# A change to a kernel

A Trainium2 kernel in Tile for eight cores. Each change is traced through the code before it is run; then its result is given, and at the end why.

## The inputs

From the reference program:

~~~python
kernel_name = 'mk_seq_postln_d1_jaxref_r4_dea2df'
~~~

The reference program's inputs, by name, type and shape, before any split over the cores:

~~~text
L0_attn_x: bfloat16 [4, 1024, 256]
L0_attn_norm1_w: bfloat16 [256]
L0_attn_Wx: bfloat16 [256, 256]
L0_attn_Wy: bfloat16 [256, 256]
L0_attn_conv_w: bfloat16 [4, 256]
L0_attn_conv_b: bfloat16 [256]
L0_attn_Wi: bfloat16 [256, 256]
L0_attn_Wa: bfloat16 [256, 256]
L0_attn_lam: bfloat16 [256]
L0_attn_Wo: bfloat16 [256, 256]
L0_attn_norm2_w: bfloat16 [256]
L0_attn_Wg: bfloat16 [256, 1024]
L0_attn_Wu: bfloat16 [256, 1024]
L0_attn_Wd: bfloat16 [1024, 256]
L0_ffn_W1: bfloat16 [256, 1024]
L0_ffn_b1: bfloat16 [1024]
L0_ffn_W2: bfloat16 [1024, 256]
L0_ffn_b2: bfloat16 [256]
~~~

## The kernel

This version passes the check below.

~~~python
import concourse.bass as bass
import concourse.tile as tile
from concourse import mybir
from concourse.libnrt import PhysicalAddress, get_dma_mask_from_physical, logical_to_physical_core_id
from concourse.masks import make_identity
F32 = mybir.dt.float32
BF = mybir.dt.bfloat16
ALU = mybir.AluOpType
ACT = mybir.ActivationFunctionType
AX = mybir.AxisListType
ENG = mybir.EngineType
EPS_RMS = 1e-6
EPS_LN = 1e-5
NWARM = 9
GROUPS = [list(range(8))]
def input_shard_spec():
    return {"L0_attn_x": (("core_a", "core_b"), None, None)}
class K:
    pass
def kernel(tc, ins, outs):
    nc = tc.nc
    with (
        tc.tile_pool(name="cst", bufs=1) as cst,
        tc.tile_pool(name="sb", bufs=2) as sb,
        tc.tile_pool(name="ps", bufs=1, space=bass.MemoryType.PSUM) as ps,
    ):
        recv = [cst.tile([128, 8, 6], F32, name=f"recv{c}") for c in range(2)]
        outg = [cst.tile([128, 8, 256], BF, name=f"outg{t}") for t in range(4)]
        with tc.collective(
            replica_groups=GROUPS,
            shared_outs=[r[:] for r in recv] + [o[:] for o in outg],
            sems=6,
        ) as cc:
            with tc.manual_schedule(engines={ENG.PE, ENG.Activation, ENG.Pool, ENG.SP, ENG.DVE}):
                body(tc, nc, ins, outs, cst, sb, ps, cc, recv, outg)
def body(tc, nc, ins, outs, cst, sb, ps, cc, recv, outg):
    V, S, G, T = nc.vector, nc.scalar, nc.gpsimd, nc.tensor
    out = outs[0]
    x = ins["L0_attn_x"]
    xh = cst.tile([36, 2, 256], BF, name="xh")
    V.memset(xh[:].bitcast(F32), 0.0)
    zero = cst.tile([128, 512], BF, name="zero")
    V.memset(zero[:].bitcast(F32), 0.0)
    xall = cst.tile([128, 8, 256], BF, name="xall")
    xv = x[0].rearrange("(n p) d -> p n d", p=128)
    nc.sync.dma_start(out=xall[:, 0:4, :], in_=xv[:, 0:4, :])
    veca = cst.tile([14, 128], BF, name="veca")
    vecb = cst.tile([10, 128], BF, name="vecb")
    def load_vec(eng, t, r0, nm):
        eng.dma_start(out=t, in_=ins[nm].rearrange("(k p) -> k p", p=128))
    S.preload_act_table(ACT.Sqrt)
    S.dma_start(out=veca[6:14, :], in_=ins["L0_attn_conv_w"].rearrange("t (k p) -> (t k) p", p=128))
    load_vec(S, veca[0:2, :], 0, "L0_attn_norm1_w")
    pidS = nc.scalar.partition_id()
    load_vec(S, veca[2:4, :], 0, "L0_attn_conv_b")
    load_vec(S, veca[4:6, :], 0, "L0_attn_lam")
    xseg = x[0].rearrange("(s r) d -> s r d", r=256)
    nc.sync.dma_start(out=xh[32:36, :, :], in_=x[0].rearrange("(s r) d -> r s d", r=256)[252:256, 1:3, :])
    nc.sync.dma_start(out=xh[0:4, 1, :], in_=xseg[0, 252:256, :])
    W = {}
    def load_w(key, name):
        w = ins[name]
        t = cst.tile([128, w.shape[0] // 128, w.shape[1]], BF, name="w_" + key)
        nc.sync.dma_start(out=t[:], in_=w.rearrange("(k p) n -> p k n", p=128))
        W[key] = t
    load_w("x", "L0_attn_Wx")
    nc.sync.dma_start(out=xall[:, 4:8, :], in_=xv[:, 4:8, :])
    load_w("y", "L0_attn_Wy")
    load_w("a", "L0_attn_Wa")
    load_w("i", "L0_attn_Wi")
    load_w("o", "L0_attn_Wo")
    load_w("g", "L0_attn_Wg")
    load_w("u", "L0_attn_Wu")
    load_vec(nc.sync, vecb[0:2, :], 0, "L0_attn_norm2_w")
    load_vec(nc.sync, vecb[2:10, :], 0, "L0_ffn_b1")
    b2bc = cst.tile([128, 256], BF, name="b2bc")
    nc.sync.dma_start(out=b2bc[:], in_=ins["L0_ffn_b2"].rearrange("(o n) -> o n", o=1).broadcast_to([128, 256]))
    load_w("d", "L0_attn_Wd")
    load_w("1", "L0_ffn_W1")
    load_w("2", "L0_ffn_W2")
    nhalf = cst.tile([128, 2], F32, name="nhalf")
    V.memset(nhalf[:], -0.5)
    epsr = cst.tile([128, 1], F32, name="epsr")
    V.memset(epsr[:], EPS_RMS)
    epsl = cst.tile([128, 1], F32, name="epsl")
    V.memset(epsl[:], EPS_LN)
    ms1 = [cst.tile([128, 3], F32, name=f"ms1{c}") for c in range(2)]
    V.memset(ms1[0][:], 1.0)
    hsel = cst.tile([128, 2], F32, name="hsel")
    V.memset(hsel[:, 0:1], 0.0)
    V.memset(hsel[:, 1:2], 1.0)
    ident = cst.tile([128, 128], BF, name="ident")
    make_identity(nc, ident[:])
    pidV = nc.vector.partition_id()
    half = pidV % 2
    pair = pidV // 2
    halfS = pidS % 2
    ones = cst.tile([128, 128], BF, name="ones")
    V.memset(ones[:], 1.0)
    hf = cst.tile([128, 1], F32, name="hf")
    V.tensor_copy(out=hf[:], in_=hsel[:, bass.ds(half, 1)])
    def mm_tile(nm, shape=(128, 2, 256)):
        return ps.tile(list(shape), F32, name=nm, tag="mm", bufs=4)
    def tok_tile(nm):
        return ps.tile([128, 2, 256], F32, name=nm, tag="tok", bufs=2)
    def tp_tile(nm, w=256):
        return [ps.tile([128, w], BF, name=nm, tag="tp", bufs=2) for _ in range(2)]
    wtile = [tok_tile("warm")]
    def warm(n, w=512):
        for i in range(n):
            T.matmul(wtile[0][:].rearrange("p a b -> p (a b)")[:, 0:w], lhsT=zero[:, 0:128], rhs=zero[:, 0:w], start=True, stop=True)
    warm(5)
    pidT = nc.tensor.partition_id()
    halfT = pidT % 2
    C = [K(), K()]
    for c in range(2):
        C[c].xtT = [xall[:, bass.ds(halfT * 2 + (4 * c + n), 1), :].rearrange("p a b -> p (a b)") for n in range(2)]
        C[c].xt = [xall[:, bass.ds(half * 2 + (4 * c + n), 1), :].rearrange("p a b -> p (a b)") for n in range(2)]
        C[c].xtS = [xall[:, bass.ds(halfS * 2 + (4 * c + n), 1), :].rearrange("p a b -> p (a b)") for n in range(2)]
    def stats(c):
        k = C[c]
        junk = sb.tile([128, 2, 256], BF, name="junk")
        v = c
        V.tensor_tensor_reduce(out=junk[:, v, :], in0=k.xt[v], in1=k.xt[v], scale=1.0 / 256, scalar=0.0,
                               op0=ALU.mult, op1=ALU.add, accum_out=ms1[c][:, v : v + 1])
        if c == 0:
            junkh = sb.tile([36, 256], BF, name="junkh")
            S.activation(out=junkh[:], in_=xhS, func=ACT.Square, scale=1.0 / 16, accum_out=ms1[c][0:36, 2:3])
        a = 1 - c
        S.activation(out=junk[:, a, :], in_=k.xtS[a], func=ACT.Square, scale=1.0 / 16, accum_out=ms1[c][:, a : a + 1])
    xhS = xh[:, bass.ds(halfS, 1), :].rearrange("p a b -> p (a b)")
    xhT = xh[:, bass.ds(halfT, 1), :].rearrange("p a b -> p (a b)")
    dgh = cst.tile([36, 36], BF, name="dgh")
    def diag1(c):
        k = C[c]
        k.dr = sb.tile([128, 2, 128], BF, name="dr")
        for n in range(2):
            V.tensor_scalar(out=k.dr[:, n, :], in0=ident[:], scalar1=k.r1[:, n : n + 1], scalar2=None, op0=ALU.mult)
        if c == 0:
            V.tensor_scalar(out=dgh[:], in0=ident[0:36, 0:36], scalar1=k.r1[0:36, 2:3], scalar2=None, op0=ALU.mult)
    def rstd1(c):
        k = C[c]
        if c == 0:
            k.sd = sb.tile([128, 3], F32, name="sd")
            S.activation(out=k.sd[:], in_=ms1[c][:], func=ACT.Sqrt, bias=epsr[:])
            k.r1 = sb.tile([128, 3], F32, name="rs1")
            V.reciprocal(out=k.r1[:], in_=k.sd[:])
        else:
            k.r1 = rstd_of(ms1[c][:, 0:2], EPS_RMS, 2, "1")
        diag1(c)
    def rb_mm(c):
        k = C[c]
        b = 32 * c
        k.rb = mm_tile("rb", (128, 260))
        for n in range(2):
            T.matmul(k.rb[:, 4 + n * 128 : 132 + n * 128], lhsT=ones[:], rhs=k.dr[:, n, :], start=True, stop=True)
        T.matmul(k.rb[:, 0:4], lhsT=ones[b : b + 4, :], rhs=dgh[b : b + 4, b : b + 4], start=True, stop=True)
    def rbs_(c):
        k = C[c]
        k.rbs = sb.tile([128, 260], F32, name="rbs")
        V.tensor_copy(out=k.rbs[:], in_=k.rb[:])
    def tp1(c):
        k = C[c]
        tp = tp_tile("tp1", 292)
        b = 32 * c
        for kk in range(2):
            fs = slice(kk * 128, kk * 128 + 128)
            T.transpose(tp[kk][:, 0:36], xhT[:, fs], ident[0:36, 0:36])
            for n in range(2):
                T.transpose(tp[kk][:, b + 4 + n * 128 : b + 4 + n * 128 + 128], k.xtT[n][:, fs], ident[:])
        k.tp = [t[:, b : b + 260] for t in tp]
    def vecs_a():
        vf = cst.tile([128, 14], F32, name="vfa")
        vps = ps.tile([128, 14], BF, name="vpsa", tag="mm", bufs=4)
        T.transpose(vps[:], veca[:], ident[0:14, 0:14])
        return vf, vps
    def tT(c):
        k = C[c]
        k.tT = sb.tile([128, 2, 260], BF, name="tT")
        for kk in range(2):
            V.tensor_scalar(out=k.tT[:, kk, :], in0=k.tp[kk], scalar1=n1w[:, kk : kk + 1], scalar2=None, op0=ALU.mult)
    def wx(c):
        k = C[c]
        k.xps = []
        for e in range(2):
            p = mm_tile("xps", (128, 260))
            for kk in range(2):
                T.matmul(p[:], lhsT=W["x"][:, kk, e * 128 : e * 128 + 128], rhs=k.tT[:, kk, :], start=kk == 0, stop=kk == 1)
            k.xps.append(p)
    def xev(c):
        k = C[c]
        k.xs = sb.tile([128, 2, 260], F32, name="xs")
        for e in range(2):
            V.tensor_copy(out=k.xs[:, e, :], in_=k.xps[e][:])
    def xb(c, e):
        k = C[c]
        if e == 0:
            k.xb = sb.tile([128, 2, 260], BF, name="xb")
        if c == 0:
            V.tensor_tensor(out=k.xb[:, e, :], in0=k.xs[:, e, :], in1=k.rb[:], op=ALU.mult)
        else:
            V.tensor_tensor(out=k.xb[:, e, :], in0=k.xps[e][:], in1=k.rbs[:], op=ALU.mult)
    def conv(c):
        k = C[c]
        k.cps = []
        for e in range(2):
            p = mm_tile("cps", (128, 256))
            for t in range(4):
                T.matmul(p[:], lhsT=dg[:, e, t, :], rhs=k.xb[:, e, t + 1 : t + 257], start=t == 0, stop=t == 3)
            k.cps.append(p)
    def proj(w, rhs, nm, alloc=None):
        p = (alloc or mm_tile)(nm)
        for e in range(2):
            for kk in range(2):
                T.matmul(p[:, e, :], lhsT=W[w][:, kk, e * 128 : e * 128 + 128], rhs=rhs(kk), start=kk == 0, stop=kk == 1)
        return p
    main = slice(4, 260)
    def y_mm(c):
        k = C[c]
        k.yp = proj("y", lambda kk: k.tT[:, kk, main], "yp", tok_tile if c == 0 else mm_tile)
    def xc_(c, es=(0, 1)):
        k = C[c]
        if 0 in es:
            k.xc = sb.tile([128, 2, 256], BF, name="xc")
        for e in es:
            if c == 0 and e == 1:
                S.activation(out=k.xc[:, e, :], in_=k.cps[e][:], func=ACT.Identity, bias=cb[:, e : e + 1])
                continue
            V.tensor_scalar(out=k.xc[:, e, :], in0=k.cps[e][:], scalar1=cb[:, e : e + 1], scalar2=None, op0=ALU.add)
    def zr_mm(c):
        k = C[c]
        k.zr = []
        for e in range(2):
            p = mm_tile("zr", (128, 256))
            for kk in range(2):
                T.matmul(p[:], lhsT=W["a"][:, kk, e * 128 : e * 128 + 128], rhs=k.xc[:, kk, :], start=kk == 0, stop=kk == 1)
            k.zr.append(p)
    def zi_mm(c):
        k = C[c]
        k.zi = proj("i", lambda kk: k.xc[:, kk, :], "zi")
    def y_evac0():
        k = C[0]
        k.y = sb.tile([128, 2, 256], BF, name="y")
        V.tensor_tensor(out=k.y[:], in0=k.yp[:], in1=k.rbs[:, main].unsqueeze(1).broadcast_to([128, 2, 256]), op=ALU.mult)
    def q0():
        k = C[0]
        y2 = sb.tile([128, 2, 256], BF, name="y2")
        G.tensor_tensor(out=y2[:], in0=k.y[:], in1=k.y[:], op=ALU.mult)
        G.tensor_scalar(out=y2[:], in0=y2[:], scalar1=0.044715, scalar2=1.0, op0=ALU.mult, op1=ALU.add)
        k.q = sb.tile([128, 2, 256], BF, name="q")
        G.tensor_tensor(out=k.q[:], in0=y2[:], in1=k.y[:], op=ALU.mult)
    def act_tr(c):
        k = C[c]
        k.tr = sb.tile([128, 2, 256], F32, name="tr")
        k.ti = sb.tile([128, 2, 256], BF, name="ti")
        k.a = sb.tile([128, 2, 256], F32, name="a")
        k.sm = sb.tile([128, 2], F32, name="sm")
        for e in range(2):
            if c == 0:
                S.activation(out=k.tr[:, e, :], in_=k.zr[e][:], func=ACT.Tanh, scale=0.5)
            else:
                S.activation(out=k.tr[:, e, :], in_=k.zr[e][:], func=ACT.Tanh, scale=0.5, accum_out=k.sm[:, e : e + 1])
    def act_a(c, e):
        k = C[c]
        S.activation(out=k.a[:, e, :], in_=k.tr[:, e, :], func=ACT.Exp, scale=sp4[:, e : e + 1], bias=sp4[:, e : e + 1])
    def act_ti(c):
        k = C[c]
        S.activation(out=k.ti[:], in_=k.zi[:], func=ACT.Tanh, scale=0.5)
    def parg1():
        k = C[1]
        k.parg = sb.tile([128, 2], F32, name="parg")
        V.scalar_tensor_tensor(out=k.parg[:], in0=k.sm[:], scalar=256.0, in1=sp4[:], op0=ALU.add, op1=ALU.mult)
    def pexp1():
        S.activation(out=C[1].snd[:, 4:6], in_=C[1].parg[:], func=ACT.Exp)
    def m_sq(c, e, eng=None):
        k = C[c]
        if e == 0:
            k.m = sb.tile([128, 2, 256], F32, name="m")
        if eng is not None:
            eng.tensor_tensor(out=k.m[:, e, :], in0=k.a[:, e, :], in1=k.a[:, e, :], op=ALU.mult)
        else:
            V.scalar_tensor_tensor(out=k.m[:, e, :], in0=k.a[:, e, :], scalar=1.0, in1=k.a[:, e, :], op0=ALU.mult, op1=ALU.mult)
    def m_fix(c):
        k = C[c]
        V.tensor_scalar(out=k.m[:], in0=k.m[:], scalar1=1.0, scalar2=-1e-12, op0=ALU.subtract, op1=ALU.min)
    def dve_u(c):
        k = C[c]
        k.u = sb.tile([128, 2, 256], BF, name="u")
        V.scalar_tensor_tensor(out=k.u[:], in0=k.ti[:], scalar=1.0, in1=k.xc[:], op0=ALU.add, op1=ALU.mult)
    def act_sqrt(c):
        k = C[c]
        k.s = sb.tile([128, 2, 256], BF, name="s")
        for e in range(2):
            S.activation(out=k.s[:, e, :], in_=k.m[:, e, :], func=ACT.Sqrt, scale=-0.25)
    def scan_(c):
        k = C[c]
        k.b = sb.tile([128, 2, 256], BF, name="b")
        k.hl = sb.tile([128, 2, 256], F32, name="hl")
        for e in range(2):
            V.tensor_tensor(out=k.b[:, e, :], in0=k.s[:, e, :], in1=k.u[:, e, :], op=ALU.mult)
        for e in range(2):
            V.tensor_tensor_scan(out=k.hl[:, e, :], data0=k.a[:, e, :], data1=k.b[:, e, :], initial=0.0, op0=ALU.mult, op1=ALU.add)
        V.tensor_copy(out=k.snd[:, 0:2], in_=k.hl[:, :, 255])
        inc = cc.remote_dma_broadcast_einops(recv[c][:], k.snd[:], remote_sem=cc.sems[c], repeat="R p f -> S p R f")
        cc.wait_inc(cc.sems[c], inc, acquire=[recv[c][:]])
    def carry(c):
        k = C[c]
        rv = recv[c][:].rearrange("p (b h) f -> p b (h f)", h=2)[:, bass.ds(pair, 1), :].rearrange("p a f -> p (a f)")
        k.cv = sb.tile([128, 2], F32, name="carry")
        V.tensor_scalar(out=k.cv[:], in0=rv[:, 0:2], scalar1=hf[:], scalar2=None, op0=ALU.mult)
    def rescan(c, n, w=128):
        k = C[c]
        if n == 0:
            k.hs = sb.tile([128, 2, 256], BF, name="hs")
            k.hy = sb.tile([128, 2, 256], BF, name="hy")
        lo = n * w
        sl = slice(lo, lo + w)
        for e in range(2):
            init = k.cv[:, e : e + 1] if n == 0 else k.hs[:, e, lo - 1 : lo]
            V.tensor_tensor_scan(out=k.hs[:, e, sl], data0=k.a[:, e, sl], data1=k.b[:, e, sl], initial=init, op0=ALU.mult, op1=ALU.add)
        V.tensor_tensor(out=k.hy[:, :, sl], in0=k.hs[:, :, sl], in1=k.w[:, :, sl], op=ALU.mult)
    def carry1():
        k = C[1]
        rv = recv[1][:].rearrange("p (b h) f -> p b (h f)", h=2)[:, bass.ds(pair, 1), :].rearrange("p a f -> p (a f)")
        LA, PA, HB = rv[:, 0:2], rv[:, 4:6], rv[:, 8:10]
        sel = sb.tile([128, 2, 2], F32, name="sel")
        V.tensor_tensor(out=sel[:, 1, :], in0=PA, in1=HB, op=ALU.mult)
        V.tensor_copy(out=sel[:, 0, :], in_=HB)
        V.tensor_tensor(out=sel[:, 1, :], in0=sel[:, 1, :], in1=LA, op=ALU.add)
        cv = sel[:, bass.ds(half, 1), :].rearrange("p a f -> p (a f)")
        k.cv = cv
    def th0():
        k = C[0]
        k.th = sb.tile([128, 2, 256], BF, name="th")
        S.activation(out=k.th[:], in_=k.q[:], func=ACT.Tanh, scale=0.7978845608028654)
    def w0():
        k = C[0]
        k.w = sb.tile([128, 2, 256], BF, name="wy")
        G.tensor_scalar(out=k.th[:], in0=k.th[:], scalar1=0.5, scalar2=0.5, op0=ALU.mult, op1=ALU.add)
        for n in range(2):
            sl = slice(n * 128, n * 128 + 128)
            G.tensor_tensor(out=k.w[:, :, sl], in0=k.th[:, :, sl], in1=k.y[:, :, sl], op=ALU.mult)
    def y_evac1():
        k = C[1]
        k.yr = sb.tile([128, 2, 256], F32, name="yr")
        S.activation(out=k.yr[:], in_=k.yp[:], func=ACT.Copy)
    def y_scale1():
        k = C[1]
        k.y = sb.tile([128, 2, 256], BF, name="y")
        G.tensor_tensor(out=k.y[:], in0=k.yr[:], in1=k.rbs[:, main].unsqueeze(1).broadcast_to([128, 2, 256]), op=ALU.mult)
    def yg1():
        k = C[1]
        k.w = sb.tile([128, 2, 256], BF, name="wy")
        S.activation(out=k.w[:], in_=k.y[:], func=ACT.Gelu_apprx_tanh)
    def hfin0():
        V.tensor_copy(out=C[1].snd[:, 2:4], in_=C[0].hs[:, :, 255])
    def rstd_of(ms, eps, w, nm):
        ve = sb.tile([128, w], F32, name="ve" + nm)
        r = sb.tile([128, w], F32, name="rs" + nm)
        G.tensor_scalar(out=ve[:], in0=ms, scalar1=eps, scalar2=None, op0=ALU.add)
        G.tensor_tensor(out=r[:], in0=ve[:], in1=nhalf[:, 0:w], op=ALU.pow)
        return r
    def mix(c, n, p, last):
        k = C[c]
        sl = slice(n * 128, n * 128 + 128)
        for kk in range(2):
            T.matmul(p, lhsT=k.hy[:, kk, sl], rhs=W["o"][:, kk, :], start=False, stop=last and kk == 1)
    def wo(c, n):
        k = C[c]
        if n == 0:
            k.h1 = {}
            k.ms2 = sb.tile([128, 2], F32, name="ms2")
        tag, nb = ("tok", 2) if c == 0 else ("mm", 4)
        k.h1[n] = ps.tile([128, 256], F32, name="h1", tag=tag, bufs=nb)[:]
        p = k.h1[n]
        T.matmul(p, lhsT=ident[:], rhs=k.xtT[n], start=True, stop=False)
        mix(c, n, p, True)
        junk = sb.tile([128, 256], BF, name="junk2")
        S.activation(out=junk[:], in_=p, func=ACT.Square, scale=1.0 / 16, accum_out=k.ms2[:, n : n + 1])
    def un(c, n):
        k = C[c]
        if n == 0:
            k.un = sb.tile([128, 2, 256], BF, name="un")
            k.tp2 = tp_tile("tp2", 256)
        r = rstd_of(k.ms2[:, n : n + 1], EPS_RMS, 1, "2")
        if n == 0 or c == 0:
            V.tensor_scalar(out=k.un[:, n, :], in0=k.h1[n], scalar1=r[:], scalar2=None, op0=ALU.mult)
        else:
            S.activation(out=k.un[:, n, :], in_=k.h1[n], func=ACT.Copy, scale=r[:])
        for kk in range(2):
            T.transpose(k.tp2[kk][:, n * 128 : n * 128 + 128], k.un[:, n, kk * 128 : kk * 128 + 128], ident[:])
    def uT(c):
        k = C[c]
        k.uT = sb.tile([128, 2, 256], BF, name="uT")
        for kk in range(2):
            if c == 0:
                V.tensor_scalar(out=k.uT[:, kk, :], in0=k.tp2[kk][:], scalar1=n2w[:, kk : kk + 1], scalar2=None, op0=ALU.mult)
            else:
                S.activation(out=k.uT[:, kk, :], in_=k.tp2[kk][:], func=ACT.Copy, scale=n2w[:, kk : kk + 1])
    def gu_mm(c, jj):
        k = C[c]
        if jj == 0:
            k.act = sb.tile([128, 8, 256], BF, name="act")
        k.g = mm_tile("gp")
        k.u = mm_tile("up")
        for wt, p in (("g", k.g), ("u", k.u)):
            for j in range(2):
                J = (jj * 2 + j) * 128
                for kk in range(2):
                    T.matmul(p[:, j, :], lhsT=W[wt][:, kk, J : J + 128], rhs=k.uT[:, kk, :], start=kk == 0, stop=kk == 1)
    def gu_act(c, jj):
        k = C[c]
        gg = sb.tile([128, 2, 256], BF, name="gg", bufs=3)
        S.activation(out=gg[:], in_=k.g[:], func=ACT.Gelu_apprx_tanh)
        V.tensor_tensor(out=k.act[:, jj * 2 : jj * 2 + 2, :], in0=k.u[:], in1=gg[:], op=ALU.mult)
    def gu(c, jj):
        gu_mm(c, jj)
        gu_act(c, jj)
    def ln_stats(src, n, mv):
        st = sb.tile([128, 6], F32, name="st")
        V.bn_stats(out=st[:], in_=src)
        V.bn_aggr(out=mv[:, n, :], in_=st[:])
    def r0(c, n):
        k = C[c]
        if n == 0:
            k.h1s = sb.tile([128, 2, 256], F32, name="h1s")
            k.r0 = sb.tile([128, 2, 256], BF, name="r0")
        S.activation(out=k.h1s[:, n, :], in_=k.h1[n], func=ACT.Copy)
        G.tensor_tensor(out=k.r0[:, n, :], in0=k.h1s[:, n, :], in1=k.xtG[n], op=ALU.add)
    def down(c, n, lo=0, hi=8):
        k = C[c]
        if lo == 0:
            if n == 0:
                k.r1p = {}
            k.r1p[n] = ps.tile([128, 256], F32, name="r1p", tag="tok", bufs=2)
        for j in range(lo, hi):
            T.matmul(k.r1p[n][:], lhsT=k.act[:, j, n * 128 : n * 128 + 128], rhs=W["d"][:, j, :], start=j == 0, stop=False)
        if hi == 8:
            T.matmul(k.r1p[n][:], lhsT=ident[:], rhs=k.r0[:, n, :], start=False, stop=True)
    def ln1(c, n):
        k = C[c]
        if n == 0:
            k.mv1 = sb.tile([128, 2, 2], F32, name="mv")
            k.x1 = sb.tile([128, 2, 256], BF, name="x1")
            k.r3 = {}
        ln_stats(k.r1p[n][:], n, k.mv1)
        k.r3[n] = rstd_of(k.mv1[:, n, 1:2], EPS_LN, 1, "3") if c == 0 else sd_act(k.mv1[:, n, 1:2], "3")
    def sd_act(ms, nm):
        sd = sb.tile([128, 1], F32, name="sd" + nm)
        S.activation(out=sd[:], in_=ms, func=ACT.Sqrt, bias=epsl[:])
        return sd
    def recip(d, n):
        r = sb.tile([128, 1], F32, name="rrec", bufs=4)
        V.reciprocal(out=r[:], in_=d[n][:])
        d[n] = r
    def x1n(c, n):
        k = C[c]
        V.tensor_scalar(out=k.x1[:, n, :], in0=k.r1p[n][:], scalar1=k.mv1[:, n, 0:1], scalar2=k.r3[n][:], op0=ALU.subtract, op1=ALU.mult)
    def x1tp(c, n):
        k = C[c]
        if n == 0:
            k.x1b = sb.tile([128, 2, 256], BF, name="x1b")
        G.tensor_tensor(out=k.x1b[:, n, :], in0=k.x1[:, n, :], in1=b2bc[:], op=ALU.add)
        if n == 0:
            k.tp3 = tp_tile("tp3", 256)
        for kk in range(2):
            T.transpose(k.tp3[kk][:, n * 128 : n * 128 + 128], k.x1[:, n, kk * 128 : kk * 128 + 128], ident[:])
    def x1T(c):
        k = C[c]
        k.x1T = sb.tile([128, 2, 256], BF, name="x1T")
        V.tensor_copy(out=k.x1T[:, 0, :], in_=k.tp3[0][:])
        S.activation(out=k.x1T[:, 1, :], in_=k.tp3[1][:], func=ACT.Copy)
    def w1(c, jj):
        k = C[c]
        if jj == 0:
            k.h = sb.tile([128, 8, 256], BF, name="h")
        p = mm_tile("hp")
        for j in range(2):
            J = (jj * 2 + j) * 128
            for kk in range(2):
                T.matmul(p[:, j, :], lhsT=W["1"][:, kk, J : J + 128], rhs=k.x1T[:, kk, :], start=kk == 0, stop=kk == 1)
        for j in range(2):
            a = jj * 2 + j
            if (c == 0 and jj >= 2) or (c == 1 and jj != 3):
                S.activation(out=k.h[:, a, :], in_=p[:, j, :], func=ACT.Relu, bias=b1[:, a : a + 1])
            else:
                V.tensor_scalar(out=k.h[:, a, :], in0=p[:, j, :], scalar1=b1[:, a : a + 1], scalar2=0.0, op0=ALU.add, op1=ALU.max)
    def w2(c, n, lo=0, hi=8):
        k = C[c]
        if lo == 0:
            if n == 0:
                k.op = {}
                k.mv2 = sb.tile([128, 2, 2], F32, name="mv2")
            tag, nb = ("tok", 2) if c == 0 else ("mm", 4)
            k.op[n] = ps.tile([128, 256], F32, name="op", tag=tag, bufs=nb)
        p = k.op[n]
        for j in range(lo, hi):
            T.matmul(p[:], lhsT=k.h[:, j, n * 128 : n * 128 + 128], rhs=W["2"][:, j, :], start=j == 0, stop=False)
        if hi == 8:
            T.matmul(p[:], lhsT=ident[:], rhs=k.x1b[:, n, :], start=False, stop=True)
    def ln2(c, n):
        k = C[c]
        if n == 0:
            k.r4 = {}
        ln_stats(k.op[n][:], n, k.mv2)
        k.r4[n] = rstd_of(k.mv2[:, n, 1:2], EPS_LN, 1, "4") if c == 0 else sd_act(k.mv2[:, n, 1:2], "4")
    def fin(c, n):
        k = C[c]
        t = 2 * c + n
        o = sb.tile([128, 256], BF, name="o", bufs=4)
        V.tensor_scalar(out=o[:], in0=k.op[n][:], scalar1=k.mv2[:, n, 0:1], scalar2=k.r4[n][:], op0=ALU.subtract, op1=ALU.mult)
        send_to_rank0(t, o)
    def send_to_rank0(t, o):
        cs = cc.sems[2 + t]
        for arm in tc.SwitchCoreId([ENG.Pool], n=512):
            me = arm.logical % 8
            phys = [
                logical_to_physical_core_id(arm.logical - me + r, arm.node_id_4, trn_type="TRN2") for r in range(8)
            ]
            masks = [get_dma_mask_from_physical(p, phys[0]) for p in phys]
            pa = PhysicalAddress.from_phys(phys[0])
            if me == 0:
                G.tensor_copy(out=outg[t][:, 0, :], in_=o[:])
                cc.wait_inc(cs, sum(bin(m).count("1") for m in masks[1:]), acquire=[outg[t][:]])
                continue
            cc.remote_dma(
                outg[t][:, me, :],
                o[:],
                remote_sem=cs,
                pid=pa.pnc,
                routing_id=pa.rid,
                dma_engine_mask=masks[me],
            )
    def store(c, n):
        t = 2 * c + n
        ov = out.rearrange("b (c h n p) d -> c n p b h d", c=2, h=2, n=2)[c, n]
        og = outg[t][:].rearrange("p (b h) d -> p b h d", h=2)
        for h in range(2):
            nc.sync.dma_start(out=ov[:, :, h, :], in_=og[:, :, h, :])
    for c in range(2):
        C[c].snd = cst.tile([128, 6], F32, name=f"snd{c}")
        V.memset(C[c].snd[:], 0.0)
    stats(0)
    vfa, vpsa = vecs_a()
    n1w, cb, lam = vfa[:, 0:2], vfa[:, 2:4], vfa[:, 4:6]
    V.tensor_copy(out=vfa[:], in_=vpsa[:])
    tp1(0)
    warm(1)
    tT(0)
    rstd1(0)
    spl = cst.tile([128, 2], F32, name="spl")
    S.activation(out=spl[:], in_=lam, func=ACT.Softplus)
    S.preload_act_table(ACT.Exp)
    dg = cst.tile([128, 2, 4, 128], BF, name="dg")
    cw = vfa[:, 6:14].rearrange("p (t e) -> p e t", e=2)
    for e in range(2):
        G.tensor_tensor(
            out=dg[:, e, :, :],
            in0=ident[:].unsqueeze(1).broadcast_to([128, 4, 128]),
            in1=cw[:, e, :].unsqueeze(2).broadcast_to([128, 4, 128]),
            op=ALU.mult,
        )
    pidG = nc.gpsimd.partition_id()
    halfG = pidG % 2
    for c in range(2):
        C[c].xtG = [xall[:, bass.ds(halfG * 2 + (4 * c + n), 1), :].rearrange("p a b -> p (a b)") for n in range(2)]
    wx(0)
    rb_mm(0)
    xev(0)
    xb(0, 0)
    xb(0, 1)
    y_mm(0)
    conv(0)
    tp1(1)
    rbs_(0)
    xc_(0)
    tT(1)
    stats(1)
    y_evac0()
    sp4 = cst.tile([128, 2], F32, name="sp4")
    V.tensor_scalar(out=sp4[:], in0=spl[:], scalar1=-4.0, scalar2=None, op0=ALU.mult)
    zr_mm(0)
    zi_mm(0)
    wx(1)
    rstd1(1)
    q0()
    act_tr(0)
    act_a(0, 0)
    act_a(0, 1)
    act_ti(0)
    S.preload_act_table(ACT.Sqrt)
    rb_mm(1)
    y_mm(1)
    vpsb = ps.tile([128, 10], BF, name="vpsb", tag="tp", bufs=2)
    T.transpose(vpsb[:], vecb[:], ident[0:10, 0:10])
    m_sq(0, 0)
    m_sq(0, 1)
    rbs_(1)
    m_fix(0)
    xb(1, 0)
    xb(1, 1)
    conv(1)
    vfb = cst.tile([128, 10], F32, name="vfb")
    V.tensor_copy(out=vfb[:], in_=vpsb[:])
    n2w, b1 = vfb[:, 0:2], vfb[:, 2:10]
    dve_u(0)
    act_sqrt(0)
    S.preload_act_table(ACT.Exp)
    scan_(0)
    xc_(1)
    warm(8)
    th0()
    w0()
    y_evac1()
    zr_mm(1)
    zi_mm(1)
    wtile[0] = mm_tile("warm2")
    act_tr(1)
    act_a(1, 0)
    m_sq(1, 0, G)
    carry(0)
    rescan(0, 0)
    warm(2)
    act_a(1, 1)
    wo(0, 0)
    parg1()
    rescan(0, 1)
    warm(1)
    act_ti(1)
    wo(0, 1)
    pexp1()
    S.preload_act_table(ACT.Sqrt)
    y_scale1()
    hfin0()
    m_sq(1, 1)
    m_fix(1)
    warm(4)
    un(0, 0)
    dve_u(1)
    act_sqrt(1)
    S.preload_act_table(ACT.Gelu_apprx_tanh)
    warm(1)
    un(0, 1)
    uT(0)
    warm(1)
    scan_(1)
    gu(0, 0)
    yg1()
    gu(0, 1)
    r0(0, 0)
    r0(0, 1)
    carry1()
    rescan(1, 0, 256)
    gu(0, 2)
    gu(0, 3)
    down(0, 0, 0, 3)
    wo(1, 0)
    wo(1, 1)
    down(0, 0, 3, 8)
    un(1, 0)
    down(0, 1, 0, 3)
    un(1, 1)
    ln1(0, 0)
    uT(1)
    down(0, 1, 3, 8)
    x1n(0, 0)
    r0(1, 0)
    r0(1, 1)
    ln1(0, 1)
    gu(1, 0)
    x1n(0, 1)
    gu(1, 1)
    x1tp(0, 0)
    gu(1, 2)
    x1tp(0, 1)
    x1T(0)
    gu(1, 3)
    S.preload_act_table(ACT.Sqrt)
    w1(0, 0)
    w1(0, 1)
    down(1, 0)
    ln1(1, 0)
    down(1, 1)
    recip(C[1].r3, 0)
    ln1(1, 1)
    x1n(1, 0)
    recip(C[1].r3, 1)
    x1n(1, 1)
    w1(0, 2)
    w1(0, 3)
    x1tp(1, 0)
    w2(0, 0)
    x1tp(1, 1)
    x1T(1)
    w2(0, 1)
    ln2(0, 0)
    w1(1, 0)
    ln2(0, 1)
    fin(0, 0)
    w1(1, 1)
    w1(1, 2)
    fin(0, 1)
    w1(1, 3)
    w2(1, 0)
    ln2(1, 0)
    w2(1, 1)
    recip(C[1].r4, 0)
    ln2(1, 1)
    fin(1, 0)
    recip(C[1].r4, 1)
    fin(1, 1)
    pidP = nc.sync.partition_id()
    with tc.If(pidP == 0):
        for c in range(2):
            for n in range(2):
                store(c, n)
~~~

## The check

Each version is built for the chip and then run in the instruction-level simulator with its race detector on. The run must end, and the outputs must be finite and agree with the reference within bounds. A version can fail by a data race, a semaphore race, a deadlock, NaN or inf, wrong values, a read of memory that it has not written, or a refusal by the build. The simulator fills memory that was never written with NaN and refuses most reads of bytes that still belong to an earlier tile. Tile gives a tile its slot at its first write; tiles of one tag take their slots in the order in which the code first writes them, while other ready work may be reordered; a deadlock over slots is found when the kernel is built. The race detector takes semaphore waits and drains, with what follows from them, as order. Queue order serves between TensorE's matmuls and transposes, except in the row-tile case below; on another engine it does not order a compute instruction's write after an earlier compute instruction's read, whatever the distance. It also counts as data races, when nothing orders them, two engines on one PSUM bank and 32-partition quadrant, reads included; two matmuls from different row tiles of one tiling mode into one bank and quadrant; and two Pool instructions in which different Q7 cores both read or both write the same 16 partitions, the cores being counted from each operand's start partition. A wait on an engine's compute instruction covers its earlier compute instructions. Most reads of SBUF or PSUM bytes last written under another tensor's name are refused, padding included.

## Change 1, to the kernel above

~~~diff
--- before.py
+++ after.py
@@ -44,19 +44,18 @@
     xall = cst.tile([128, 8, 256], BF, name="xall")
     xv = x[0].rearrange("(n p) d -> p n d", p=128)
     nc.sync.dma_start(out=xall[:, 0:4, :], in_=xv[:, 0:4, :])
-    veca = cst.tile([14, 128], BF, name="veca")
+    vecn = cst.tile([2, 128], BF, name="vecn")
+    vecw = cst.tile([8, 128], BF, name="vecw")
+    vecl = cst.tile([4, 128], BF, name="vecl")
     vecb = cst.tile([10, 128], BF, name="vecb")
-    def load_vec(eng, t, r0, nm):
+    def load_vec(eng, t, nm):
         eng.dma_start(out=t, in_=ins[nm].rearrange("(k p) -> k p", p=128))
     S.preload_act_table(ACT.Sqrt)
-    S.dma_start(out=veca[6:14, :], in_=ins["L0_attn_conv_w"].rearrange("t (k p) -> (t k) p", p=128))
-    load_vec(S, veca[0:2, :], 0, "L0_attn_norm1_w")
-    pidS = nc.scalar.partition_id()
-    load_vec(S, veca[2:4, :], 0, "L0_attn_conv_b")
-    load_vec(S, veca[4:6, :], 0, "L0_attn_lam")
     xseg = x[0].rearrange("(s r) d -> s r d", r=256)
+    load_vec(nc.sync, vecn[:], "L0_attn_norm1_w")
+    nc.sync.dma_start(out=xh[0:4, 1, :], in_=xseg[0, 252:256, :])
     nc.sync.dma_start(out=xh[32:36, :, :], in_=x[0].rearrange("(s r) d -> r s d", r=256)[252:256, 1:3, :])
-    nc.sync.dma_start(out=xh[0:4, 1, :], in_=xseg[0, 252:256, :])
+    nc.sync.dma_start(out=vecw[:], in_=ins["L0_attn_conv_w"].rearrange("t (k p) -> (t k) p", p=128))
     W = {}
     def load_w(key, name):
         w = ins[name]
@@ -71,8 +70,8 @@
     load_w("o", "L0_attn_Wo")
     load_w("g", "L0_attn_Wg")
     load_w("u", "L0_attn_Wu")
-    load_vec(nc.sync, vecb[0:2, :], 0, "L0_attn_norm2_w")
-    load_vec(nc.sync, vecb[2:10, :], 0, "L0_ffn_b1")
+    load_vec(nc.sync, vecb[0:2, :], "L0_attn_norm2_w")
+    load_vec(nc.sync, vecb[2:10, :], "L0_ffn_b1")
     b2bc = cst.tile([128, 256], BF, name="b2bc")
     nc.sync.dma_start(out=b2bc[:], in_=ins["L0_ffn_b2"].rearrange("(o n) -> o n", o=1).broadcast_to([128, 256]))
     load_w("d", "L0_attn_Wd")
@@ -91,7 +90,10 @@
     V.memset(hsel[:, 1:2], 1.0)
     ident = cst.tile([128, 128], BF, name="ident")
     make_identity(nc, ident[:])
+    load_vec(G, vecl[0:2, :], "L0_attn_lam")
+    load_vec(G, vecl[2:4, :], "L0_attn_conv_b")
     pidV = nc.vector.partition_id()
+    pidS = nc.scalar.partition_id()
     half = pidV % 2
     pair = pidV // 2
     halfS = pidS % 2
@@ -109,9 +111,10 @@
     def warm(n, w=512):
         for i in range(n):
             T.matmul(wtile[0][:].rearrange("p a b -> p (a b)")[:, 0:w], lhsT=zero[:, 0:128], rhs=zero[:, 0:w], start=True, stop=True)
-    warm(5)
     pidT = nc.tensor.partition_id()
     halfT = pidT % 2
+    T.matmul(wtile[0][:, 0, :], lhsT=zero[:, bass.ds(halfT * 128, 128)], rhs=zero[:, 0:256], start=True, stop=True)
+    warm(3)
     C = [K(), K()]
     for c in range(2):
         C[c].xtT = [xall[:, bass.ds(halfT * 2 + (4 * c + n), 1), :].rearrange("p a b -> p (a b)") for n in range(2)]
@@ -169,11 +172,12 @@
             for n in range(2):
                 T.transpose(tp[kk][:, b + 4 + n * 128 : b + 4 + n * 128 + 128], k.xtT[n][:, fs], ident[:])
         k.tp = [t[:, b : b + 260] for t in tp]
-    def vecs_a():
-        vf = cst.tile([128, 14], F32, name="vfa")
-        vps = ps.tile([128, 14], BF, name="vpsa", tag="mm", bufs=4)
-        T.transpose(vps[:], veca[:], ident[0:14, 0:14])
-        return vf, vps
+    vps = mm_tile("vps", (128, 14))
+    vf = cst.tile([128, 14], F32, name="vf")
+    def vec_tp(t, lo):
+        n = t.shape[0]
+        T.matmul(vps[:, lo : lo + n], lhsT=t[:], rhs=ident[0:n, 0:n], start=True, stop=True)
+        V.tensor_copy(out=vf[:, lo : lo + n], in_=vps[:, lo : lo + n])
     def tT(c):
         k = C[c]
         k.tT = sb.tile([128, 2, 260], BF, name="tT")
@@ -541,18 +545,19 @@
         C[c].snd = cst.tile([128, 6], F32, name=f"snd{c}")
         V.memset(C[c].snd[:], 0.0)
     stats(0)
-    vfa, vpsa = vecs_a()
-    n1w, cb, lam = vfa[:, 0:2], vfa[:, 2:4], vfa[:, 4:6]
-    V.tensor_copy(out=vfa[:], in_=vpsa[:])
+    n1w, lam, cb = vf[:, 0:2], vf[:, 10:12], vf[:, 12:14]
+    vec_tp(vecn, 0)
     tp1(0)
     warm(1)
     tT(0)
+    vec_tp(vecw, 2)
     rstd1(0)
+    S.preload_act_table(ACT.Softplus)
     spl = cst.tile([128, 2], F32, name="spl")
     S.activation(out=spl[:], in_=lam, func=ACT.Softplus)
     S.preload_act_table(ACT.Exp)
     dg = cst.tile([128, 2, 4, 128], BF, name="dg")
-    cw = vfa[:, 6:14].rearrange("p (t e) -> p e t", e=2)
+    cw = vf[:, 2:10].rearrange("p (t e) -> p e t", e=2)
     for e in range(2):
         G.tensor_tensor(
             out=dg[:, e, :, :],
@@ -566,6 +571,7 @@
         C[c].xtG = [xall[:, bass.ds(halfG * 2 + (4 * c + n), 1), :].rearrange("p a b -> p (a b)") for n in range(2)]
     wx(0)
     rb_mm(0)
+    vec_tp(vecl, 10)
     xev(0)
     xb(0, 0)
     xb(0, 1)
~~~

### Trace

1. Hunks in order.
 - `veca` [14,128] becomes `vecn` [2,128], `vecw` [8,128] and `vecl` [4,128]. `load_vec` loses its unused `r0` parameter.
 - The Activation-queue loads go. `vecn`, the two `xh` loads and `vecw` are now on `nc.sync`, and `pidS` is removed there.
 - The two `vecb` calls drop the extra argument.
 - After `make_identity`, Pool issues two loads into `vecl` (lam into rows 0:2, conv_b into rows 2:4). `pidS` is read after `pidV`.
 - `warm(5)` becomes one matmul with a register-offset `lhsT`, followed by `warm(3)`.
 - `vecs_a` becomes `vps` (tag "mm", fp32 [128,14]), `vf` [128,14] and `vec_tp`.
 - In the main sequence: `vec_tp(vecn, 0)` comes before `tp1(0)`, and `vec_tp(vecw, 2)` after `tT(0)`. A Softplus preload is added, and `lam`, `cb` and `cw` get new columns.
 - `vec_tp(vecl, 10)` comes after `rb_mm(0)`.

2. Source tiles. `vecn` gets both rows from norm1_w (256 values as 2x128). `vecw` gets 8 rows, "(t k)" with t=4 and k=2. `vecl` gets rows 0:2 from lam and rows 2:4 from conv_b. Every row is written by a DMA under its own name before its matmul appears in the code. All three tiles start at partition 0, so `lhsT=t[:]` and `rhs=ident[0:n, 0:n]` share partitions 0..n-1. The Pool DMAs are plain bf16 copies, which the Trainium skill allows on SWDGE. Nothing is wrong here.

3. `load_vec` signature. The remaining calls are `load_vec(nc.sync, vecn[:], "L0_attn_norm1_w")`, two for `vecl` and two for `vecb`, all with three arguments. None with four remains. Closed.

4. `pidS` placement. Does anything use it before its new line? `halfS = pidS % 2` follows it directly, and `xtS` and `xhS` are later still. Closed.

5. `xh` loads. The two destinations are `xh[0:4, 1, :]` and `xh[32:36, :, :]`, which are disjoint, and both follow `V.memset(xh...)`. Only their order is swapped. Tile makes each wait on the memset, and the readers wait on both. Closed by disjoint partitions.

6. New warm matmul. `lhsT=zero[:, bass.ds(halfT * 128, 128)]` with halfT 0 or 1 covers columns 0:128 or 128:256 of a 512-column tile that is memset in full. The output `wtile[0][:, 0, :]` is [128,256] fp32, half of one 2 KiB bank. `rhs=zero[:, 0:256]` matches in width. `halfT` is defined on the two lines above it. The operands are legal and initialised.

7. `vec_tp` arithmetic. The matmul computes t.T @ I, giving [128,n] in fp32 from bf16 operands. The result is exact, and M=128 covers all partitions. Columns are 0:2 for `vecn`, 2:10 for `vecw` and 10:14 for `vecl`, 14 in all, matching the shape. Each uses `start=True` in the same bank. Does a later one destroy the earlier columns? `start` clears written-bits over the bank but not the data, and no group here is left open, so each one simply overwrites its own columns.

8. Bank conflict on `vps`. VectorE copies `vps[:, 0:2]` while PE could write `vps[:, 2:10]` in the same bank. The column ranges are disjoint, so address tracking alone would not order them. Tile, however, serialises pairs of two engines on one bank within a tensor, so the second matmul waits for the first copy. Closed.

9. Slots of "mm" (4). First writes run: `vps` in `vec_tp(vecn, 0)`, `xps` e=0 and e=1 in `wx(0)`, and `rb` in `rb_mm(0)`. That makes four live, none waiting. `vec_tp(vecl, 10)` reuses `vps` while it is still held. The fifth, `cps` e=0 in `conv(0)`, needs the `vps` slot. Its last reader is the vector copy in `vec_tp(vecl, 10)`, issued before `xev(0)` and `xb(0, e)`. That copy waits only for PE's matmul, which follows `rb_mm(0)`. The sixth, `cps` e=1, needs the first `xps`, whose last reader for c=0 is `xev(0)`. `conv(0)` already needs `xb`, which comes after `xev`. No cycle.

10. Does the in-order vector queue block? The order is the `stats(0)` work, the copy of 0:2, the two `tT(0)` operations, the copy of 2:10, then the reciprocal and `diag1(0)`. PE's order is `vecn`, `tp1(0)`, `warm(1)`, `vecw`, `wx(0)`, `rb_mm(0)`, `vecl`. The `vecw` matmul waits for a copy issued earlier, and `rb_mm(0)` waits for `diag1(0)`, which comes after the 2:10 copy. No wait points backwards.

11. Who writes each column of `vf` before its first read?
 - `n1w = vf[:, 0:2]` is first read in `tT(0)`, after `vec_tp(vecn, 0)`. Good.
 - `cw = vf[:, 2:10].rearrange("p (t e) -> p e t", e=2)` is read by Pool building `dg`, after `vec_tp(vecw, 2)`. Row index 2t+k matches "(t e)". Good.
 - `cb = vf[:, 12:14]` holds `vecl` rows 2:4 (conv_b). Its first read is in `xc_(0)`, after `vec_tp(vecl, 10)`. Good.
 - `lam = vf[:, 10:12]` is read by `S.activation(out=spl[:], in_=lam, func=ACT.Softplus)`. That line stands directly after `rstd1(0)` and the preload, before `dg`, `wx(0)` and `rb_mm(0)`. The only writer of columns 10:12 is the copy in `vec_tp(vecl, 10)`, several lines later.

12. Can Tile still put the writer first? Tile records dependencies in the order the instructions are traced. With the read traced first, the later copy into `vf[:, 10:14]` becomes a write after a read and waits for the activation. So there is no race: the order is enforced, in the wrong direction. `manual_schedule` covers these engines as well. Could something else have filled the columns? `vf` has no memset, and the earlier copies touch 0:2 and 2:10 only. `cst` has `bufs=1`, and `vf` is its own tile. Columns 10:12 are therefore unwritten on every schedule.

13. Consequence. The activation reads 2 columns on 128 partitions that were never written, filled with NaN. If the run went on, `spl` would give `sp4` through `V.tensor_scalar(out=sp4[:], in0=spl[:], scalar1=-4.0, ...)`, and NaN would reach `act_a` and the outputs. The read itself comes first.

14. Remaining place. `S.preload_act_table(ACT.Softplus)` follows the Sqrt in `rstd1(0)` and precedes the only Softplus. It touches no buffer, and the later Exp preload stands. No further fault.

15. Weighing. Slots, banks, shapes and operands hold. The certain fault is the Softplus read of `vf[:, 10:12]` ahead of its only writer, the same on every schedule and core. The forecast is a read of unwritten memory, with NaN as its downstream face.

Verdict before the run: it reads memory that it has not written, or goes out of bounds (chance of passing: 3 in 100).

### Result

The version read memory that it had not written, or went out of bounds.

~~~text
concourse.bass_interp.WorkerFailure: Worker process crashed during simulation: 1 (exit code 1), 2 (exit code 1), 3 (exit code 1), 4 (exit code 1), 5 (exit code 1), 6 (exit code 1), 7 (exit code 1), 8 (exit code 1)
Worker 1 raised RuntimeError: Attempt to read data for sbuf tensor vf_190 (id: 40) accessed memory that's uninitialized
(The other workers' errors are in this exception's `raised`, and on stderr.)
~~~

## Trying a fix

Step 11 found it: the uninitialized read of `vf_190` is the Softplus read of `lam`, `vf[:, 10:12]`, traced before its sole writer `vec_tp(vecl, 10)`. A repair must trace the writer first. Moving the Softplus later keeps the late Pool loads from holding TensorE earlier.

~~~diff
--- before.py
+++ after.py
@@ -554,7 +554,4 @@
     rstd1(0)
     S.preload_act_table(ACT.Softplus)
-    spl = cst.tile([128, 2], F32, name="spl")
-    S.activation(out=spl[:], in_=lam, func=ACT.Softplus)
-    S.preload_act_table(ACT.Exp)
     dg = cst.tile([128, 2, 4, 128], BF, name="dg")
     cw = vf[:, 2:10].rearrange("p (t e) -> p e t", e=2)
@@ -573,4 +570,7 @@
     rb_mm(0)
     vec_tp(vecl, 10)
+    spl = cst.tile([128, 2], F32, name="spl")
+    S.activation(out=spl[:], in_=lam, func=ACT.Softplus)
+    S.preload_act_table(ACT.Exp)
     xev(0)
     xb(0, 0)
~~~

The Softplus now depends on the copy that fills columns 10:14, and `sp4` still reads `spl` later. ScalarE waits for that copy, whose chain needs `rb_mm(0)` and `diag1(0)`; their ScalarE input is `rstd1(0)`, still ahead in the queue, so no cycle appears. No tile or slot is added. A fault hidden behind the early stop, in the register-offset warm matmul or the shared `vps` bank, is the remaining small risk. Chance of passing: 90 in 100.

The patched version passed the check.

The pass bears out the cause and shows neither the register-offset warm matmul nor the shared `vps` bank to be a fault under the check; the patched version was not run on a chip. The patch cures: `lam` is filled before it is read. ScalarE now waits for the late copy, giving up the early Softplus and Exp preload. Moving `vec_tp(vecl, 10)` up would also serve, but puts its matmul ahead of `wx(0)`.

## Why change 1 failed

Dependencies follow the order in which the lines are traced, so a read traced before its only writer meets unwritten bytes. That unwritten memory holds NaN and that such a read is refused comes from the check's text and the message. Before the change one copy, `V.tensor_copy(out=vfa[:], in_=vpsa[:])`, filled all 14 columns before `lam` was used. A chip would be harmed (not run): the activation would take stale SBUF bytes as `lam`.

The trace in hindsight. The forecast was right. Steps 11 and 12 decided it. One claim in step 9 is false: "That copy waits only for PE's matmul". In the failing version the copy in `vec_tp(vecl, 10)` also overwrites `vf[:, 10:12]` after the Softplus has read them, so it waits for that activation too, as step 12 says. The activation waits for nothing that comes later, so the finding of no cycle stands. Step 4's "follows it directly" is also inexact: the lines for `half` and `pair` stand between `pidS` and `halfS`, and neither uses `pidS`, so its finding stands. Step 9's finding that the slots do not deadlock is borne out, since the failing version was built and run, and the patched version, with the same `vec_tp` calls and tags, passed.

To carry over. When one copy that fills a whole tile is split into copies that fill its column ranges at different points, match each named slice to the copy that fills it and check that this copy precedes the slice's first read in the code.
